# A change to a kernel

A Trainium2 kernel in raw Bass. Each change is traced through the code before it is run; then its result is given, and at the end why.

## The inputs

From the reference program:

~~~python
kernel_name = 'mk_lm_tower_d1_tok_ids512_r4_e95f8c'
~~~

The reference program's inputs, by name, type and shape:

~~~text
x: int32 [32, 512]
L0_tok_byte_emb: float32 [64, 128]
L0_tok_ngram_emb: float32 [6, 25000, 128]
L0_tok_ngram_gates: float32 [6]
L0_tok_W_enc: float32 [128, 256]
L0_tok_b_enc: float32 [128]
L0_attn_WQ: float32 [3, 4, 128, 32]
L0_attn_WK: float32 [3, 4, 128, 32]
L0_attn_WV: float32 [3, 4, 128, 32]
L0_attn_WG: float32 [3, 128, 128]
L0_attn_WO: float32 [3, 128, 128]
L0_attn_gn_w: float32 [3, 128]
L0_attn_gn_b: float32 [3, 128]
L0_attn_ln1_w: float32 [3, 128]
L0_attn_ln1_b: float32 [3, 128]
L0_attn_ln2_w: float32 [3, 128]
L0_attn_ln2_b: float32 [3, 128]
L0_attn_ffn_w1: float32 [3, 128, 512]
L0_attn_ffn_b1: float32 [3, 512]
L0_attn_ffn_w2: float32 [3, 512, 128]
L0_attn_ffn_b2: float32 [3, 128]
L0_ffn_W1: float32 [8, 128, 256]
L0_ffn_b1: float32 [8, 256]
L0_ffn_W2: float32 [8, 256, 128]
L0_ffn_b2: float32 [8, 128]
L0_ffn_Wg: float32 [128, 8]
L0_ffn_bg: float32 [8]
~~~

## The kernel

This version passes the check below. Parts that the changes do not touch are left out, as marked.

~~~python
from contextlib import ExitStack
import numpy as np
import concourse.bass as bass
from concourse import mybir
F32 = mybir.dt.float32
BF16 = mybir.dt.bfloat16
I32 = mybir.dt.int32
U32 = mybir.dt.uint32
ALU = mybir.AluOpType
ACT = mybir.ActivationFunctionType
AX_X = mybir.AxisListType.X
P = 128
S = 512
CH = S // P
H = 128
HEADS = 4
HD = H // HEADS
LAYERS = 3
FFN = 512
FB = FFN // P
VOCAB = 64
GRAMS = (3, 4, 5, 6, 7, 8)
NG = len(GRAMS)
HASHES = 25000
E = 8
EH = 256
EB = EH // P
DONE = 1 << 20
LATER_GATHERS = (7.05, 12.5, 21.34, 22.17, 59.24, 65.47, 86.1, 94.55, 101.98, 104.91, 113.22, 119.36)
SETUP_AT = {
    "pool sums": (31.5, 33, 34.5, 36),
    "pool rest": (39, 40),
    "dve front": (4, 7, 10, 13, 16, 19, 22, 25, 28, 31, 34),
    "dve middle": (38,),
    "dve back": (40, 41, 42),
    "dve layer1": (46, 50),
    "dve layer2": (60, 64),
}
FIRST_GATHERS = ((-15, -13.75, -12.5, -11.25, -10, -8.75, -7.5, -6.25, -5, -3.75, -2.5, -1.25), (-15, -13.75, -12.5, -11.25, -10, -8.75, -7.5, -6.25, -5, -3.75, -2.5, -1.25), (-15, -13.75, -12.5, -11.25, -10, -8.75, -7.5, -6.25, -5, -3.75, -2.5, -1.25), (-15, -13.75, -12.5, -11.25, -10, -8.75, -7.5, -6.25, -5, -3.75, -2.5, -1.25))
NEXT_GATHERS = ((30, 32.6, 35.2, 37.8, 40.4, 43, 45.6, 48.2, 50.8, 53.4, 56, 58.6), (30, 32.6, 35.2, 37.8, 40.4, 43, 45.6, 48.2, 50.8, 53.4, 56, 58.6), (30, 32.6, 35.2, 37.8, 40.4, 43, 45.6, 48.2, 50.8, 53.4, 56, 58.6), (30, 32.6, 35.2, 37.8, 40.4, 43, 45.6, 48.2, 50.8, 53.4, 56, 58.6))
LAGS = ((0.09, 11.97), (28.45, 40.29))
EARLY = ((-28.98, -2.51), (18.9, 32.82))
FIRST_UNIT = {
    "turn": (12.4, 18.4, 36.45, 56.1), "up": (15.8, 27, 44.4, 56.2), "down": (22.9, 32.4, 49.6),
    "up_weights": (9.9, 10, 31, 51.4), "copy_T": (11.4, 20.4, 37.4, 52.8), "relu": (16.4, 27.9, 48.4, 53),
    "normed": (7.4, 17.4, 31.4, 51), "biased": (16.4, 30, 45.9), "result": (24.4, 36.4, 50.9),
    "rows": (31.9, 43.8, 58.4)}
CLOSING = ((2.87, 3.04), (0.35, 0.57))
AT = {
    "pool rstd1": ((-145.21, 1.48, 0.25), (32.6, 0.79, 0.07), (-145.21, 1.48, 0.25), (32.6, 0.79, 0.07)),
    "pool rstd2": ((1.21, 3.35, 0.76), (2.66, 0.99, 0.49), (1.21, 3.35, 0.76), (2.66, 0.99, 0.49)),
    "act norm1_T": ((0.42, 1.94, -0.3), (1.29, 0, 3.24), (0.42, 1.94, -0.3), (1.29, 0, 3.24)),
    "act v": ((8.03, 5.59, 6.42), (5.29, 5.53, 6.08), (8.03, 5.59, 6.42), (5.29, 5.53, 6.08)),
    "act qkT": ((-12.08, 10.24, 7.54), (8.14, 11.51, 6.74), (-12.08, 10.24, 7.54), (8.14, 11.51, 6.74)),
    "act sq": ((19.47, 14.9, 15.77), (16.27, 16, 14.51), (19.47, 14.9, 15.77), (16.27, 16, 14.51)),
    "act ss1": ((27.41, 25.96, 26.16), (29.39, 27.01, 25.36), (27.41, 25.96, 26.16), (29.39, 27.01, 25.36)),
    "act xn2": ((0, 1.45, 0.68), (-131.63, -51.05, -27.12), (0, 1.45, 0.68), (-131.63, -51.05, -27.12)),
    "act norm2_T": ((-29.12, -39.86, -90.47), (2.18, 1.53, 1.85), (-29.12, -39.86, -90.47), (2.18, 1.53, 1.85)),
    "act gelu0": ((6.59, 7.37, 5.81), (6.54, 8.32, 4.78), (6.59, 7.37, 5.81), (6.54, 8.32, 4.78)),
    "act gelu1": ((-133.13, 4.16, -52.43), (-152.48, -86, 3.65), (-133.13, 4.16, -52.43), (-152.48, -86, 3.65)),
    "act ss2": ((11.78, 9.41, 96.5), (11.66, 10.23, 26.39), (11.78, 9.41, 96.5), (11.66, 10.23, 26.39)),
# ... lines 62 to 109 left out
FIRST_AT = {
# ... lines 111 to 158 left out
    "dve mom0": ((49.01,), (50.98,), (49.01,), (50.98,)),
    "dve x0": ((55.73,), (61.84,), (55.73,), (61.84,)),
    "dve row": ((3.29,), (3.34,), (3.29,), (3.34,)),
    "dve rn": ((18.99,), (12.1,), (18.99,), (12.1,)),
    "dve pick": ((45.26,), (46.24,), (45.26,), (46.24,)),
    "dve slot": ((62.46,), (66.06,), (62.46,), (66.06,)),
    "pe accT": ((23.67,), (25.55,), (23.67,), (25.55,)),
    "pe h0": ((40.43,), (42.85,), (40.43,), (42.85,)),
    "pe rT": ((23.68,), (32.7,), (23.68,), (32.7,)),
    "pe logits": ((43.09,), (43.68,), (43.09,), (43.68,)),
    "pe places": ((59.05,), (59.99,), (59.05,), (59.99,)),
}
TILE = 512
TC = TILE // P
SETS = 4
EARLY_ROUNDS = 2
SUB = 256
SC = SUB // P
EPS = 1e-5
ROW = H + 4
NORMS = 2 * LAYERS
OWN = NORMS - 1
APART = 0.35
WIDE = H + 1
LT_COLS = 4 * H + WIDE + FFN + FB * WIDE
EXPERT_COLS = EH + EB * H + EB + H
def columns(widths):
    at, out = 0, {}
    for name, width in widths:
        out[name] = slice(at, at + width)
        at += width
    return out, at
CONST, CONST_COLS = columns([
# ... lines 192 to 195 left out
PARAM, PARAM_COLS = columns([
# ... lines 197 to 199 left out
LW, _ = columns([("qk", 2 * H), ("v", H), ("g", H), ("o", WIDE), ("w1", FFN), ("w2", FB * WIDE)])
EW, _ = columns([("w1", EH), ("b1", EB), ("w2", EB * H), ("b2", H)])
UP_COLS = EH + EB
def constants(n_tokens):
# ... lines 204 to 213 left out
    sign = np.tile([-1.0, 1.0], half)
    cos, sin = np.repeat(np.cos(ang), 2, 1), np.repeat(np.sin(ang), 2, 1) * sign
    up = np.repeat(scale, 2, 1)[:, None, :] * decay[:, :, None]
    both = [(cos[:, None, :] * m, sin[:, None, :] * m) for m in (up, 1.0 / up)]
# ... lines 218 to 237 left out
def tower_program(nc, x, gram_table, layer_w, params, consts, expert_w, out):
    n_tokens = out.shape[0]
    batches = n_tokens // S
    pairs = batches // 2
    rows = n_tokens // P
    region = n_tokens + TILE
    tiles = n_tokens // SUB + E - 1
    units = -(-tiles // (2 * SETS)) * SETS
    early_tiles = 2 * SETS * EARLY_ROUNDS
    later = 2 * units + 2 * SETS - early_tiles
    assert later <= 80 and units >= 2 * SETS * EARLY_ROUNDS
    assert (n_tokens - 4 * S - E * (SUB - 1)) // SUB >= early_tiles
    slots = nc.dram_tensor("routed_rows", (E * region + TILE, ROW), F32, kind="Internal").ap()
    with ExitStack() as ctx:
        def sb(name, shape, dt=F32):
            return ctx.enter_context(nc.sbuf_tensor(name, shape, dt))
        def sem(name):
            return ctx.enter_context(nc.semaphore(name))
        def two(make, name, *a):
            return [make(f"{name}{s}", *a) for s in range(2)]
        def halves(name):
            return [[sem(f"{name}{st}_{h}") for h in range(2)] for st in range(2)]
# ... lines 260 to 274 left out
        def const(name):
            return con[:, CONST[name]]
        def param(name, k=None, width=1):
            a = par[:, PARAM[name]]
            return a if k is None else a[:, k * width:(k + 1) * width]
# ... lines 280 to 288 left out
        X = two(sb, "X", [P, CH, WIDE + 1])
# ... lines 290 to 302 left out
        V = two(sb, "V", [P, CH, H])
# ... lines 304 to 313 left out
        A = [hid[s][:, :, :, :].rearrange("p h (c x) (y q) -> p h c (x y) q", c=2, q=P) for s in range(2)]
# ... lines 315 to 323 left out
        top = two(sb, "top", [P, CH])
        picked = two(sb, "picked", [P, CH, E])
        pick_bf = two(sb, "pick_bf", [P, CH, E], BF16)
        place = two(sb, "place", [P, CH, E])
        slot_f = two(sb, "slot_f", [P, CH])
        slot = two(sb, "slot", [P, CH], U32)
        base = sb("base", [P, CH + 1, E])
        def lent(buf, at, shape, dt=F32):
            flat_buf = buf[:, :, :] if len(buf.shape) == 3 else buf[:, :, :, :].rearrange("p a c n -> p (a c) n")
            flat_buf = flat_buf.rearrange("p a n -> p (a n)")
            n = int(np.prod(shape))
            v = flat_buf[:, at:at + n]
            v = v if dt == buf.dtype else v.bitcast(dt)
            return v if len(shape) == 1 else v.rearrange("p (a n) -> p a n", a=shape[0])
        GP = NG * P
        PAIR = 2 * CH
        REST = rows - PAIR
        win = sb("win", [P, 8, rows])
        xf = lent(hid[0], 0, [P + 8])
        def hash_buffers(cols, make):
            n = cols.stop - cols.start
            f = [make(k, [NG, n]) for k in range(5)]
            return dict(cols=cols, n=n, hv=f[0], quot=f[1], limb=f[2:4], quot_i=f[4].bitcast(I32),
                        mod_i=[f[2].bitcast(I32), f[3].bitcast(I32), f[0].bitcast(I32)], lane=make(5, [4, n]))
        pair_hash = lent(hid[0], P + 8, [5 * NG + 4, PAIR])
        rest_hash = [lent(hid[1], 0, [NG, REST]), lent(hid[1], NG * REST, [NG, REST]), sb("rest_limb", [P, NG, REST])]
        spare_hash = lent(qm[1], 0, [2 * NG + 4, REST])
        hashes = [
            hash_buffers(slice(0, PAIR), lambda k, shape: pair_hash[:, k * NG:k * NG + shape[0], :]),
            hash_buffers(slice(PAIR, rows), lambda k, shape: (rest_hash[k][:, :, :] if k < 3
                         else spare_hash[:, (k - 3) * NG:(k - 3) * NG + shape[0], :]))]
        sched = sb("sched", [1, 2, early_tiles + later], I32)
# ... lines 356 to 380 left out
        psum = ctx.enter_context(nc.psum_tensor("psum", [P, 8, 512], F32))
        def bank(s, k):
            return psum[:, 4 * s + k, :]
        def unit_banks(it, j):
            if isinstance(it, int) and it == 0 and j < 2:
                return [bank(0, k) for k in ((0, 2, 0, 2), (0, 1, 0, 1))[j]]
            return [bank(j % 2, k) for k in range(4)]
        def chunks(ap):
            return ap.rearrange("p (c n) -> p c n", c=CH)
        s_con, s_par, s_lw, s_x = sem("con_loaded"), sem("par_loaded"), sem("lw_loaded"), sem("x_loaded")
        s_v = sem("vector_steps_done")
# ... lines 392 to 449 left out
        r_pos = two(sem, "places_in_psum")
        r_slot = two(sem, "slots_ready")
        r_done = two(sem, "rows_scattered")
        e_pad = sem("tile_ends_padded")
        def each_set(name):
            return [sem(f"{name}{j}") for j in range(SETS)]
# ... lines 456 to 468 left out
        def nth(it, per, k):
            return it * per + (k + 1)
        def tile_of(it, j, t):
            tile = it * 2 * SETS + (2 * j + t)
            return slice(tile, tile + 1) if isinstance(it, int) else bass.ds(tile, 1)
        def expert_of(eng, it, j, t):
            return eng.value_load(sched[0:1, 1, tile_of(it, j, t)], min_val=0, max_val=E - 1)
        def weights(ex, name, first=0, width=None):
            at = EW[name].start + first
            stop = EW[name].stop if width is None else at + width
            return ew[:, bass.ds(ex, 1), at:stop]
        def flat(ap):
            return ap.rearrange("p a n -> p (a n)")
        def expert_up(ex):
            return ew[:, bass.ds(ex, 1), 0:UP_COLS].rearrange("p a n -> p (a n)")
        def wait_apart(eng, signal, value, carrier):
            eng.wait_ge(signal, value)
            eng.sem_inc(carrier, 1)
        ATTEND, FEED = 29.8, 14.4
        FIRST, EMBED, ROUTE = 20, 70.6, 62
        def one_by_one(lag, *parts):
            start = lag
            for part, length in parts:
                for point in part:
                    yield start + point
                start += length
        def by_progress(*streams):
            at = [next(stream, DONE) for stream in streams]
            while min(at) < DONE:
                n = at.index(min(at))
                at[n] = next(streams[n], DONE)
        def sequences(s, h, attend, feed):
            for it in range(pairs):
                for l in range(LAYERS):
                    yield attend(it, s, l, h), ATTEND
                    yield feed(it, s, l, h), FEED
        def early(part, after=0):
            for point in part:
                yield after + APART * point
        def beside(s, h, embed, route):
            yield early(embed(0, s, h)), FIRST + ROUTE + LAGS[s][h] - EARLY[s][h]
            for it in range(pairs):
                if it + 1 < pairs:
                    yield embed(it + 1, s, h), EMBED
                    yield route(it, s, h), ROUTE if it + 2 < pairs else ROUTE + EMBED
                else:
                    yield early(route(it, s, h), CLOSING[s][h]), 0
        def spaced(part, name):
            for n, _ in enumerate(part):
                yield SETUP_AT[name][n]
        def main_program(embed, attend, feed, route, *others, setup=None, first_unit=None):
            streams = [(s, h, LAGS[s][h]) for s in range(2) for h in range(2)]
            by_progress(*[one_by_one(lag + FIRST, *sequences(s, h, attend, feed)) for s, h, lag in streams],
                        *[one_by_one(EARLY[s][h], *beside(s, h, embed, route)) for s, h, _ in streams],
                        *[one_by_one(EARLY[s][h], *other(s, h)) for s, h, _ in streams for other in others],
                        *([one_by_one(LAGS[0][0], (setup(), 0))] if setup else []),
                        *([one_by_one(FIRST + pairs * LAYERS * (ATTEND + FEED), (first_unit(), 0))] if first_unit else []))
        def at(name, it, s, h, l=0):
            if it == 0:
                return FIRST_AT[name][2 * s + h][l]
            return AT[name][2 * s + h][l]
        def half_chunks(h):
            return range(2 * h, 2 * h + 2)
        CS = [slice(2 * h, 2 * h + 2) for h in range(2)]
        TS = [slice(2 * h * P, (2 * h + 2) * P) for h in range(2)]
        def wide(ap):
            return ap[:, 0:2 * WIDE].rearrange("p (c n) -> p c n", n=WIDE)
        def bank_a(s, h):
            return bank(s, 2 * h)
        def bank_b(s, h):
            return bank(s, 2 * h + 1)
        @block.sync
        def _(sp):
            def pad_rows(at):
                sp.dma_start(slots[at, :].rearrange("(p c) w -> p c w", p=P), pad[:, :, :]).then_inc(e_pad, 16)
# ... lines 544 to 556 left out
            pad_rows(slice(E * region, E * region + SUB))
            for it in range(1, pairs):
                for s in range(2):
                    sp.wait_ge(hot[s], nth(it - 1, 2, 1))
                    sp.dma_start(xb[s][:, :], x[it * 2 + s:it * 2 + s + 1, :].partition_broadcast(P))\
                      .then_inc(x_in[s], 16)
            for s in range(2):
                sp.wait_ge(x_in[s], 16 * pairs)
            def load_rows(off, j, t):
                sp.dma_start(er[j][:, SC * t:SC * (t + 1), :],
                             slots[off, :].rearrange("(c p) w -> p c w", p=P)).then_inc(e_in[j], 16)
            def rows_of(it, j):
                for t in range(2):
                    off = sp.value_load(sched[0:1, 0, tile_of(it, j, t)], min_val=0, max_val=E * region)
                    load_rows(bass.ds(off, SUB), j, t)
            def next_rows(it, j):
                sp.wait_ge(e_hb, nth(it, SETS, j))
                rows_of(it + 1, j)
            for h in range(2):
                for s in range(2):
                    sp.wait_ge(acc_step[s][h], pairs * NG)
            for e in range(E):
                sp.dma_start(ew[:, e, :], expert_w[e]).then_inc(e_w, 16)
            sp.wait_ge(s_hash_f, FIRST_TILES)
            for s in range(2):
                sp.wait_ge(r_done[s], 16 * CH * (pairs - 2))
            for j in range(3):
                rows_of(0, j)
            sp.wait_ge(y_p[0], nth(pairs * LAYERS - 1, 2, 1))
            rows_of(0, 3)
            for j in range(3):
                next_rows(0, j)
            sp.wait_ge(s_hash_f, ENDS)
            for e in range(E):
                end = sp.value_load(pad_from[0:1, e:e + 1], min_val=0, max_val=E * region)
                pad_rows(bass.ds(end, SUB))
            next_rows(0, 3)
            for s in range(2):
                sp.wait_ge(r_done[s], 16 * CH * pairs)
            sp.wait_ge(e_pad, 16 * (E + 1))
            sp.wait_ge(s_hash_f, SCHEDULED)
            with sp.Fori(EARLY_ROUNDS - 1, units // SETS) as it:
                for j in range(SETS):
                    next_rows(it, j)
            for j in range(SETS):
                sp.wait_ge(e_in[j], (units // SETS + 1) * 32)
            sp.wait_ge(e_w, 16 * E)
        @block.gpsimd
        def _(pool):
            pool.memset(xi[:, :], 0).then_inc(s_p, 1)
            r24, r12 = pow(1 << 40, 1, HASHES), pow(1 << 20, 1, HASHES)
            for k, v in enumerate((r24, r12, -HASHES)):
# ... lines 609 to 613 left out
                def times(k):
                    return mult_i[:, k:k + 1].unsqueeze(2).to_broadcast([P, NG, b["n"]])
                def after(ins):
                    done[0] += 1
                    ins.then_inc(s_p, 1)
                    pool.wait_ge(s_p, done[0])
# ... lines 620 to 629 left out
            def mod_rest(b, ready):
                def times(k):
                    return mult_i[:, k:k + 1].unsqueeze(2).to_broadcast([P, NG, b["n"]])
                yield
                pool.wait_ge(s_hash_f, ready)
                done[0] += 1
                pool.tensor_tensor(b["quot_i"], b["quot_i"], times(2), ALU.mult).then_inc(s_p, 1)
                yield
                pool.wait_ge(s_p, done[0])
                pool.tensor_tensor(b["mod_i"][0], b["mod_i"][0], b["quot_i"], ALU.add).then_inc(s_hash_i, 1)
            for part in (mod_sum(hashes[0], PAIR_MOD), mod_rest(hashes[0], PAIR_QUOT)):
                for _ in part:
                    pass
            pool.wait_ge(s_hash_f, PAIR_IDX)
            def setup():
                yield from spaced(mod_sum(hashes[1], REST_MOD), "pool sums")
                yield from spaced(mod_rest(hashes[1], REST_QUOT), "pool rest")
            step = [0]
            def link(ins):
                step[0] += 1
                ins.then_inc(s_pool, 1)
                pool.wait_ge(s_pool, step[0])
            def gathered(it, s, h):
                for n in range(2 * NG):
                    yield (FIRST_GATHERS[2 * s + h], NEXT_GATHERS[2 * s + h], LATER_GATHERS)[min(it, 2)][n]
                    if n == 0 and it == 1:
                        pool.wait_ge(s_hash_f, REST_IDX)
                    if n == 0 and it:
                        pool.wait_ge(acc_step[s][h], it * NG)
                    g, c = n // 2, 2 * h + n % 2
                    at = (it * 2 + s) * CH + c
                    pool.indirect_dma_start(grams[s][:, g, c, :], None, gram_table,
                                            bass.IndirectOffsetOnAxis(ap=idx_all[:, g, at:at + 1], axis=0))\
                        .then_inc(g_done[s][h], 16)
            def gathers(s, h):
                for it in range(pairs):
                    yield gathered(it, s, h), (FIRST + LAGS[s][h] - EARLY[s][h], 72, 3 * (ATTEND + FEED))[min(it, 2)]
            def norm_rstd(it, s, k, h):
                pool.wait_ge(n_ss[s][h], nth(it, OWN, k))
                pool.tensor_tensor(rstd[s][:, CS[h]], ss[s][:, CS[h]], const("half")[:, 0:2], ALU.pow)\
                    .then_inc(n_rstd[s][h], 1)
            def rstd_in_place(ap):
                return pool.tensor_tensor(ap, ap, const("half")[:, 0:2].unsqueeze(2), ALU.pow)
            def embed(it, s, h):
                yield at("pool rstd0", it, s, h)
                pool.wait_ge(x0_mom[s], nth(it, 2, h))
                rstd_in_place(side_mom[s][:, CS[h], 1:2]).then_inc(x0_scale[s], 1)
                yield at("pool rstd", it, s, h)
                pool.wait_ge(x0_ss[s], nth(it, 2, h))
                pool.tensor_tensor(rstd0[s][:, CS[h]], ss0[s][:, CS[h]], const("half")[:, 0:2], ALU.pow)\
                    .then_inc(x0_r[s], 1)
            def attend(it, s, l, h):
                if l:
                    yield at("pool rstd1", it, s, h, l)
                    norm_rstd(it, s, 2 * l - 1, h)
                yield at("pool gr", it, s, h, l)
                n = CH * HEADS // 2
                c = slice(h * n, (h + 1) * n)
                pool.wait_ge(y_ms[s], nth(it * LAYERS + l, 2, h))
                pool.tensor_tensor(gr[s][:, c], ms[s][:, c], const("half")[:, 0:n], ALU.pow).then_inc(y_r[s], 1)
            def feed(it, s, l, h):
                yield at("pool rstd2", it, s, h, l)
                norm_rstd(it, s, 2 * l, h)
            def route(it, s, h):
                yield at("pool rstd_r", it, s, h)
                pool.wait_ge(r_mom[s], nth(it, 2, h))
                rstd_in_place(row[s][:, CS[h], H + 2:H + 3]).then_inc(r_scale[s], 1)
                yield at("pool scatter", it, s, h)
                pool.wait_ge(r_slot[s], nth(it, 2, h))
                for c in half_chunks(h):
                    pool.indirect_dma_start(slots, bass.IndirectOffsetOnAxis(ap=slot[s][:, c:c + 1], axis=0),
                                            row[s][:, c, :], None).then_inc(r_done[s], 16)
            def store_rows(j, count=TC):
                for c in range(count):
                    pool.indirect_dma_start(out, bass.IndirectOffsetOnAxis(ap=e_id[:, j, c:c + 1], axis=0),
                                            ey[j][:, c, :], None, bounds_check=n_tokens - 1, oob_is_err=False)\
                        .then_inc(e_out[j], 16)
            def first_unit():
                for j in range(3):
                    yield FIRST_UNIT["rows"][j]
                    pool.wait_ge(e_ys, nth(0, SETS, j + 2))
                    store_rows(j)
            main_program(embed, attend, feed, route, gathers, setup=setup, first_unit=first_unit)
            for s in range(2):
                for h in range(2):
                    pool.wait_ge(g_done[s][h], pairs * (16 * NG * 2))
            def rows_out(it, last=False):
                for j in range(SETS):
                    wait_apart(pool, e_ys, nth(it, SETS, j + 2), waits_passed)
                    store_rows(j, SC if last and j == SETS - 1 and tiles < 2 * units else TC)
            pool.wait_ge(e_ys, nth(0, SETS, SETS + 1))
            store_rows(SETS - 1)
# ... lines 722 to 724 left out
            for j in range(SETS):
                unused = TC - SC if j == SETS - 1 and tiles < 2 * units else 0
                pool.wait_ge(e_out[j], 16 * ((units // SETS) * TC - unused))
        @block.scalar
        def _(act):
            act.wait_ge(s_hash_T, 1)
            for part in (slice(0, PAIR), slice(PAIR, rows)):
                for n in range(2):
                    last = act.activation(win[:, 4 * n:4 * n + 4, part],
# ... lines 734 to 737 left out
            def embed(it, s, h):
                yield at("act accT", it, s, h)
                act.wait_ge(accT_p[s], nth(it, 2, h))
                act.activation(side_T[s][:, TS[h]], bank_b(s, h)[:, 0:2 * P], ACT.Copy).then_inc(accT_s[s], 1)
                yield at("act h0", it, s, h)
                act.wait_ge(h0_p[s], nth(it, 2, h))
                act.activation(h0[s][it % 2][:, CS[h], :], chunks(bank_b(s, h))[:, 0:2, :], ACT.Copy).then_inc(h0_s[s], 1)
                yield at("act ss0", it, s, h)
                act.wait_ge(x0_s[s], nth(it, 2, h))
                square_sums(ss0, squares0, X0, s, h, x0_ss[s])
            def square_sums(dst, scratch, src, s, h, ready):
                for c in half_chunks(h):
                    last = act.activation(scratch[s][:, c, :], src[s][:, c, 1:], ACT.Square, scale=float(H) ** -0.5,
                                          accum_out=dst[s][:, c:c + 1])
                last.then_inc(ready, 1)
            def norm_apply(s, h, src, scale):
                for c in half_chunks(h):
                    last = act.activation(xn[s][:, c, :], src[s][:, c, 1:WIDE], ACT.Copy, scale=scale[s][:, c:c + 1])
                last.then_inc(n_out[s][h], 1)
            def norm_T(it, s, k, h, src, w, b):
                act.wait_ge(xT_p[s][h], nth(it, NORMS, k))
                act.activation(xT[s][:, TS[h]], src[:, 0:2 * P], ACT.Identity, bias=b, scale=w).then_inc(xT_s[s][h], 1)
# ... lines 760 to 807 left out
            def route(it, s, h):
                yield at("act rT", it, s, h)
                act.wait_ge(rT_p[s], nth(it, 2, h))
                act.activation(side_T[s][:, TS[h]], bank_b(s, h)[:, 0:2 * P], ACT.Copy).then_inc(rT_s[s], 1)
            def copy_T(it, j):
                act.wait_ge(e_T, nth(it, SETS, j))
                act.activation(exT[j][:, :], unit_banks(it, j)[0], ACT.Copy).then_inc(e_xT, 1)
            def relu(it, j, blocks=range(EB)):
                for b in blocks:
                    act.wait_ge(e_hp, nth(it, SETS * EB, EB * j + b))
                    for t in range(2):
                        c = slice(SUB * t, SUB * (t + 1))
                        last = act.activation(eh[j][:, b, c], unit_banks(it, j)[1 + b][:, c], ACT.Relu,
                                              bias=up_w[j % 2][t][:, EH + b:EH + b + 1])
                    last.then_inc(e_hs, 1)
            def up_weights(it, j):
                if not (isinstance(it, int) and it == 0 and j < 2):
                    act.wait_ge(e_hs, nth(it, SETS * EB, EB * (j - 2) + EB - 1))
                for t in range(2):
                    ex = expert_of(act, it, j, t)
                    last = act.activation(up_w[j % 2][t], expert_up(ex), ACT.Copy)
                last.then_inc(e_up, 1)
            def first_unit():
                yield FIRST_UNIT["up_weights"][0]
                act.wait_ge(s_hash_f, FIRST_TILES)
                act.wait_ge(e_w, 16 * E)
                act.wait_ge(y_p[0], nth(pairs * LAYERS - 1, 2, 1))
                up_weights(0, 0)
                yield FIRST_UNIT["up_weights"][1]
# ... lines 837 to 859 left out
            def units_of(it, last_early=False):
                relu(it, 0)
                copy_T(it, 2)
                up_weights(it, 2)
                relu(it, 1)
                copy_T(it, 3)
                up_weights(it, 3)
                relu(it, 2)
                copy_T(it + 1, 0)
                if last_early:
                    act.wait_ge(s_hash_f, SCHEDULED)
                up_weights(it + 1, 0)
                relu(it, 3)
                copy_T(it + 1, 1)
                up_weights(it + 1, 1)
            for it in range(1, EARLY_ROUNDS):
                units_of(it, last_early=it == EARLY_ROUNDS - 1)
            with act.Fori(EARLY_ROUNDS, units // SETS) as it:
                units_of(it)
        @block.vector
        def _(dve):
            step = [0]
            def link(ins):
                step[0] += 1
                ins.then_inc(s_v, 1)
                dve.wait_ge(s_v, step[0])
# ... lines 886 to 888 left out
            def hash_front(b):
                hv, quot, quot_i, lane, limb, mod_i = (b[k] for k in ("hv", "quot", "quot_i", "lane", "limb", "mod_i"))
                def byte(j):
                    return win[:, j, b["cols"]]
# ... lines 893 to 924 left out
                dve.tensor_copy(mod_i[2], hv).then_inc(s_hash_f, 1)
            def hash_middle(b, sums):
                yield
                dve.wait_ge(s_hash_i, sums)
                link(dve.tensor_copy(b["quot"], b["mod_i"][0]))
                dve.tensor_scalar(b["quot_i"], b["quot"], 1.0 / HASHES, None, ALU.mult).then_inc(s_hash_f, 1)
            def hash_back(b, sums):
                hv, quot, n = b["hv"], b["quot"], b["n"]
                yield
                dve.wait_ge(s_hash_i, sums)
                link(dve.tensor_copy(hv, b["mod_i"][0]))
                link(dve.tensor_scalar(quot, hv, 0.0, float(HASHES), ALU.is_lt, ALU.mult))
# ... lines 937 to 946 left out
            def at_once(*parts):
                for part in parts:
                    for _ in part:
                        pass
# ... lines 951 to 956 left out
            def split_pemb():
                rest = pemb[:, :]
                for n in range(3):
                    link(dve.tensor_copy(pemb_part[:, n, :], rest))
                    if n < 2:
                        link(dve.tensor_tensor(pemb_rest[:, :], rest, pemb_part[:, n, :], ALU.subtract))
                        rest = pemb_rest[:, :]
                for n, rows in enumerate((slice(0, VOCAB), slice(VOCAB, P))):
                    dve.tensor_copy(pemb_bf[rows, 0, :], pemb_part[rows, n, :])
                dve.tensor_copy(pemb_bf[0:VOCAB, 1, :], pemb_part[0:VOCAB, 2, :])
                link(dve.memset(pemb_bf[VOCAB:P, 1, :], 0.0))
            split_pemb()
            dve.tensor_copy(before_bf[:, :], const("before"))
# ... lines 970 to 977 left out
            def centred(w):
                link(dve.tensor_reduce(w[:, :, 0:1], w[:, :, 1:], axis=AX_X, op=ALU.add))
                link(dve.tensor_scalar(w[:, :, 0:1], w[:, :, 0:1], 1.0 / H, None, ALU.mult))
                link(dve.tensor_tensor(w[:, :, 1:], w[:, :, 1:], w[:, :, 0:1].to_broadcast([P, w.shape[1], H]), ALU.subtract))
# ... lines 982 to 1000 left out
            def centre(l):
                yield
                wv = lw[:, l, LW["v"]].rearrange("p (n d) -> p n d", d=HD)
                link(dve.tensor_reduce(vmean[:, :], wv, axis=AX_X, op=ALU.add))
                link(dve.tensor_scalar(lw[:, l, LW["o"]], lw[:, l, LW["o"]], 0.5, None, ALU.mult))
                centred(lw[:, l, LW["o"]].unsqueeze(1))
                yield
                centred(lw[:, l, LW["w2"]].rearrange("p (f n) -> p f n", f=FB))
                link(dve.scalar_tensor_tensor(wv, vmean[:, :].unsqueeze(2).to_broadcast([P, HEADS, HD]),
                                              -1.0 / HD, wv, ALU.mult, ALU.add))
# ... lines 1011 to 1014 left out
            def centred_layer(l):
                yield from centre(l)
                dve.sem_inc(s_hash_f, 1)
            def setup():
                yield from spaced(hash_front(hashes[1]), "dve front")
                yield from spaced(hash_middle(hashes[1], 3), "dve middle")
                yield from spaced(hash_back(hashes[1], 4), "dve back")
                yield from spaced(centred_layer(1), "dve layer1")
                yield from spaced(centred_layer(2), "dve layer2")
            def norm_apply(s, h, src, scale):
                dve.tensor_tensor(xn[s][:, CS[h], :], src[s][:, CS[h], 1:WIDE],
                                  scale[s][:, CS[h]].unsqueeze(2).to_broadcast([P, 2, H]), ALU.mult).then_inc(n_out[s][h], 1)
            def side_norm(s, h, src, moments, ready):
                for c in half_chunks(h):
                    last = dve.bn_stats(side_stats[s][:, c, :], src[:, c, :])
                link(last)
                for c in half_chunks(h):
                    last = dve.bn_aggr(moments[:, c, :], side_stats[s][:, c, :])
                link(last)
                dve.tensor_scalar(moments[:, CS[h], 1:2], moments[:, CS[h], 1:2], EPS, None, ALU.add).then_inc(ready, 1)
            def side_norm_apply(s, h, src, moments, dst):
                for c in half_chunks(h):
                    last = dve.tensor_scalar(dst[:, c, :], src[:, c, :], moments[:, c, 0:1], moments[:, c, 1:2],
                                             ALU.subtract, ALU.mult)
                return last
# ... lines 1040 to 1115 left out
            def feed(it, s, l, h):
                k = it * LAYERS + l
                cs = CS[h]
                yield at("dve x", it, s, h, l)
                dve.wait_ge(ff_p[s], nth(k, 2, h))
                dve.wait_ge(y1_s[s], nth(k, 2, h))
                dve.tensor_tensor(X[s][:, cs, 0:WIDE], wide(bank_a(s, h)), Y1[s][:, cs, 0:WIDE], ALU.add).then_inc(x_s[s], 1)
            tile_no = con[0:1, CONST["tile"]][:, 0:later]
            def running_sum(counts):
                link(dve.tensor_copy(cum[0:1, 0:1], counts[:, 0:1]))
                for e in range(1, E):
                    link(dve.tensor_tensor(cum[0:1, e:e + 1], cum[0:1, e - 1:e], counts[:, e:e + 1], ALU.add))
            def full_tiles(dst, extra):
                link(dve.tensor_tensor(cnt[0:1, 0, :], base[0:1, 0, :], con[0:1, CONST["region"]], ALU.subtract))
                link(dve.tensor_scalar(cnt_i[0:1, 0, :], cnt[0:1, 0, :], float(extra), None, ALU.add))
                link(dve.tensor_scalar(cnt_i[0:1, 0, :], cnt_i[0:1, 0, :], SUB.bit_length() - 1, None,
                                       ALU.logical_shift_right))
                link(dve.tensor_copy(cnt[0:1, dst, :], cnt_i[0:1, 0, :]))
# ... lines 1134 to 1154 left out
            def route(it, s, h):
# ... lines 1156 to 1171 left out
                def each(a):
                    return a.unsqueeze(2).to_broadcast([P, 2, E])
# ... lines 1174 to 1198 left out
                link(dve.tensor_scalar(slot[s][:, cs], slot_f[s][:, cs], 0.0, None, ALU.add))
                dve.tensor_copy(slot_f[s][:, cs], slot[s][:, cs]).then_inc(r_slot[s], 1)
                if it == pairs - 3 and s == 1 and h == 1:
                    first_tiles()
            def tiles_left():
                full_tiles(1, SUB - 1)
                link(dve.tensor_tensor(cnt[0:1, 2, :], cnt[0:1, 1, :], taken[0:1, 0:E], ALU.subtract))
                running_sum(cnt[0:1, 2, :])
                link(dve.tensor_tensor(cnt[0:1, 3, :], cnt[0:1, 1, :], taken[0:1, 1:E + 1], ALU.subtract))
            def tiles_before():
                link(dve.tensor_tensor(past, cum[0:1, :].unsqueeze(1).to_broadcast([1, later, E]),
                                       tile_no.unsqueeze(2).to_broadcast([1, later, E]), ALU.is_le))
                link(dve.tensor_reduce(tiled[0:1, 0, :], past, axis=AX_X, op=ALU.add))
                link(dve.tensor_tensor(pastn, past,
                                       cnt[0:1, 3, :].unsqueeze(1).to_broadcast([1, later, E]), ALU.mult))
                link(dve.tensor_reduce(tiled[0:1, 1, :], pastn, axis=AX_X, op=ALU.add))
            def schedule():
                link(dve.tensor_tensor(tiled[0:1, 2, :], tile_no, tiled[0:1, 1, :], ALU.subtract))
                link(dve.tensor_scalar(tiled[0:1, 2, :], tiled[0:1, 2, :], taken[0:1, 0:1], None, ALU.add))
                link(dve.tensor_scalar(tiled[0:1, 2, :], tiled[0:1, 2, :], float(SUB), None, ALU.mult))
                link(dve.scalar_tensor_tensor(tiled[0:1, 2, :], tiled[0:1, 0, :], float(region), tiled[0:1, 2, :],
                                              ALU.mult, ALU.add))
                link(dve.tensor_scalar(sched[0:1, 0, early_tiles:], tiled[0:1, 2, :], float(E * region), None, ALU.min))
                dve.tensor_scalar(sched[0:1, 1, early_tiles:], tiled[0:1, 0, :], float(E - 1), None, ALU.min).then_inc(s_hash_f, 1)
            def normed(it, j):
                dve.wait_ge(e_in[j], (it + 1) * 32)
                for c in range(TC):
                    last = dve.tensor_scalar(exn[j][:, c, :], er[j][:, c, 0:H], er[j][:, c, H + 1:H + 2],
                                             er[j][:, c, H + 2:H + 3], ALU.subtract, ALU.mult)
                last.then_inc(e_xn, 1)
            def biased(it, j, first=False):
                ex = [expert_of(dve, it, j, t) for t in range(2)]
                if first:
                    dve.wait_ge(e_w, 16 * E)
                else:
                    dve.wait_ge(e_ys, nth(it - 1, SETS, j + 2))
                for t in range(2):
                    c = slice(SC * t, SC * (t + 1))
                    dve.tensor_tensor(ehb[j][:, c, :], er[j][:, c, 0:H],
                                      weights(ex[t], "b2").to_broadcast([P, SC, H]), ALU.add)
                dve.tensor_copy(e_id_in[:, j, :].unsqueeze(2), er[j][:, :, H:H + 1].bitcast(U32)).then_inc(e_hb, 1)
            def result(it, j, first=False):
                dve.wait_ge(e_yp, nth(it, SETS, j))
                dve.wait_ge(e_hb, nth(it, SETS, j))
                if not first:
                    wait_apart(dve, e_out[j], it * (16 * TC), waits_passed)
                dve.tensor_copy(e_id[:, j, :], e_id_in[:, j, :])
                dve.tensor_tensor(ey[j][:, :, :], chunks(unit_banks(it, j)[3]), ehb[j][:, :, :], ALU.add).then_inc(e_ys, 1)
            def tiles_of(it):
                for j in range(SETS):
                    if j == 0:
                        normed(it, SETS - 1)
                    else:
                        normed(it + 1, j - 1)
                    result(it, j)
                    if j < 2:
                        biased(it, j + 2)
                    else:
                        biased(it + 1, j - 2)
            def first_unit():
                dve.sem_inc(e_ys, 2)
                yield FIRST_UNIT["normed"][0]
                dve.wait_ge(xT_p[0][1], pairs * NORMS)
                normed(0, 0)
                yield FIRST_UNIT["biased"][0]
                dve.wait_ge(s_hash_f, FIRST_TILES)
                biased(0, 0, first=True)
                yield FIRST_UNIT["normed"][1]
                normed(0, 1)
                yield FIRST_UNIT["result"][0]
                result(0, 0, first=True)
                yield FIRST_UNIT["biased"][1]
                biased(0, 1, first=True)
                yield FIRST_UNIT["normed"][2]
                normed(0, 2)
                yield FIRST_UNIT["result"][1]
                result(0, 1, first=True)
                yield FIRST_UNIT["biased"][2]
                biased(0, 2, first=True)
                yield FIRST_UNIT["result"][2]
                result(0, 2, first=True)
                yield FIRST_UNIT["normed"][3]
                normed(0, 3)
            main_program(embed, attend, feed, route, setup=setup, first_unit=first_unit)
            dve.tensor_scalar(pad_from[0:1, :], base[0:1, 0, :], 0.0, None, ALU.add).then_inc(s_hash_f, 1)
            biased(0, 3, first=True)
            normed(1, 0)
            result(0, 3, first=True)
            tiles_left()
            biased(1, 0)
            normed(1, 1)
            tiles_before()
            biased(1, 1)
            schedule()
            normed(1, 2)
            dve.wait_ge(s_hash_f, SCHEDULED)
            for it in range(1, EARLY_ROUNDS):
                tiles_of(it)
            with dve.Fori(EARLY_ROUNDS, units // SETS) as it:
                tiles_of(it)
        @block.tensor
        def _(pe):
            def mm(dst, lhsT, rhs, start=True, stop=True):
                return pe.matmul(dst, lhsT, rhs, start=start, stop=stop)
            pe.wait_ge(s_hash_f, BYTES_CAST)
            for w in range(8):
                last = pe.transpose(bank(1, 2 + w // 4)[:, (w % 4) * P:(w % 4) * P + P], xf[:, w:w + P], eye)
            last.then_inc(s_hash_T, 1)
            pe.wait_ge(s_par, 16)
            mm(psum[0:VOCAB, 2, 0:H], param("byte_emb"), param("enc_byte"))
            mm(psum[VOCAB:P, 2, 0:H], param("byte_emb"), param("enc_byte")).then_inc(s_hash_T, 1)
            pe.wait_ge(s_gate_t, 2)
            pe.wait_ge(s_con, 32)
            pe.wait_ge(s_hash_f, FIRST_SETUP)
            def transposes(dst, src, cs):
                for c in cs:
                    last = pe.transpose(dst[:, c * P:(c + 1) * P], src[:, c, :], eye)
                return last
            def half_transposes(dst, src, h):
                for c in half_chunks(h):
                    last = pe.transpose(dst[:, (c % 2) * P:(c % 2 + 1) * P], src[:, c, :], eye)
                return last
            def norm_T(it, s, k, h, dst):
                pe.wait_ge(n_out[s][h], nth(it, NORMS, k))
                half_transposes(dst, xn[s], h).then_inc(xT_p[s][h], 1)
            def chunk(c):
                return slice(c * P, (c + 1) * P)
# ... lines 1326 to 1342 left out
            def attend(it, s, l, h):
# ... lines 1344 to 1347 left out
                yield at("pe proj", it, s, h, l)
                if it == 0 and l:
                    pe.wait_ge(s_hash_f, (FIRST_SETUP, SETUP_1, SETUP_2)[l])
                pe.wait_ge(xT_s[s][h], nth(it, NORMS, 2 * l))
                if l == 1 and it:
                    pe.wait_ge(r_pk[s], nth(it - 1, 2, h))
                if l == 2 and it + 1 < pairs:
                    pe.wait_ge(accT_s[s], nth(it + 1, 2, h))
                for c in half_chunks(h):
# ... lines 1357 to 1408 left out
            def feed(it, s, l, h):
# ... lines 1410 to 1416 left out
                for f in range(FB):
                    if f == 2:
                        if l == 0 and it:
                            pe.wait_ge(rT_s[s], nth(it - 1, 2, h))
                        if l == 1 and it:
                            pe.wait_ge(r_slot[s], nth(it - 1, 2, h))
                        if l == 2 and it + 1 < pairs:
                            pe.wait_ge(h0_s[s], nth(it + 1, 2, h))
                    last = mm((a, b)[f // 2][:, (f % 2) * 2 * P:(f % 2 + 1) * 2 * P], w1[:, chunk(f)], xT[s][:, TS[h]])
                    if f % 2:
                        last.then_inc(f_p[s], 1)
                for f in range(FB):
# ... lines 1429 to 1431 left out
                    for i in range(2):
                        mm(wide(a)[:, i, :], hid[s][:, h, f, chunk(i)], w2[:, f, :], f == 0 and i == 0, False)
                for i in range(2):
                    last = mm(wide(a)[:, i, :], three_bf[:, :], bias2[:, l * WIDE:(l + 1) * WIDE], False, i == 1)
                last.then_inc(ff_p[s], 1)
            def route(it, s, h):
                k, b = (it + 1) * LAYERS, bank_b(s, h)
                yield at("pe rT", it, s, h)
                pe.wait_ge(r_n[s], nth(it, 2, h))
                if it + 1 < pairs:
                    pe.wait_ge(sc_s[s], nth(k, 4, 2 * h + 1))
                half_transposes(b, side_n[s], h).then_inc(rT_p[s], 1)
                yield at("pe logits", it, s, h)
                pe.wait_ge(rT_s[s], nth(it, 2, h))
                if it + 1 < pairs:
                    pe.wait_ge(f_s[s], nth(k, 4, 2 * h + 1))
                for c in half_chunks(h):
# ... lines 1449 to 1451 left out
                pe.wait_ge(r_pk[s], nth(it, 2, h))
                if it + 1 < pairs:
                    pe.wait_ge(sc_s[s], nth(k + 1, 4, 2 * h + 1))
                p = pick_bf[s][:, CS[h], :].rearrange("p c e -> p (c e)")
                mm(b[:, 0:2 * E], before_bf[:, :], p)
                mm(b[:, 2 * E:4 * E], ones_bf[:, :], p).then_inc(r_pos[s], 1)
            def turn(it, j):
                pe.wait_ge(e_xn, nth(it, SETS, j))
                if isinstance(it, int) and it == 0 and 1 <= j <= 2:
                    pe.wait_ge(e_hs, nth(0, EB, EB * (j - 1)) + EB - 1)
                transposes(unit_banks(it, j)[0], exn[j], range(TC)).then_inc(e_T, 1)
            def up(it, j, blocks=range(EB)):
                pe.wait_ge(e_xT, nth(it, SETS, j))
                pe.wait_ge(e_up, nth(it, SETS, j))
                for b in blocks:
                    for t in range(2):
                        c = slice(SUB * t, SUB * (t + 1))
                        last = mm(unit_banks(it, j)[1 + b][:, c], up_w[j % 2][t][:, chunk(b)], exT[j][:, c])
                    last.then_inc(e_hp, 1)
            def experts(it, j):
                return [expert_of(pe, it, j, t) for t in range(2)]
            def down(it, j, ex=None):
                ex = ex or experts(it, j)
                pe.wait_ge(e_hs, nth(it, SETS * EB, EB * j + EB - 1))
                pe.wait_ge(e_ys, nth(it, SETS, j))
                for c in range(TC):
                    for b in range(EB):
                        last = mm(unit_banks(it, j)[3][:, chunk(c)], eh[j][:, b, chunk(c)],
                                  flat(weights(ex[c // SC], "w2", b * H, H)), b == 0, b == EB - 1)
                last.then_inc(e_yp, 1)
            def first_unit():
# ... lines 1483 to 1487 left out
                first = experts(0, 0)
                pe.wait_ge(x_s[0], nth(pairs * LAYERS - 1, 2, 1))
                up(0, 0)
                second = experts(0, 1)
                yield FIRST_UNIT["turn"][1]
                turn(0, 1)
                yield FIRST_UNIT["down"][0]
                down(0, 0, first)
                yield FIRST_UNIT["up"][1]
                pe.wait_ge(r_slot[0], nth(pairs - 1, 2, 0))
                up(0, 1)
                yield FIRST_UNIT["down"][1]
                down(0, 1, second)
                yield FIRST_UNIT["turn"][2]
                turn(0, 2)
                yield FIRST_UNIT["up"][2]
                third = experts(0, 2)
                pe.wait_ge(e_ys, nth(0, SETS, 3))
                up(0, 2)
                yield FIRST_UNIT["down"][2]
                pe.wait_ge(r_slot[0], nth(pairs - 1, 2, 1))
                down(0, 2, third)
                yield FIRST_UNIT["turn"][3]
                turn(0, 3)
                yield FIRST_UNIT["up"][3]
                up(0, 3)
            main_program(embed, attend, feed, route, first_unit=first_unit)
            turn(1, 0)
            down(0, 3)
            turn(1, 1)
            def units_of(it):
                up(it, 0)
                turn(it, 2)
                up(it, 1)
                down(it, 0)
                turn(it, 3)
                up(it, 2)
                down(it, 1)
                turn(it + 1, 0)
                up(it, 3)
                down(it, 2)
                turn(it + 1, 1)
                down(it, 3)
            for it in range(1, EARLY_ROUNDS):
                units_of(it)
            pe.wait_ge(s_hash_f, SCHEDULED)
            with pe.Fori(EARLY_ROUNDS, units // SETS) as it:
                units_of(it)
def packed(inputs):
    a = {k: np.asarray(v) for k, v in inputs.items()}
    def t(name):
        return a["L0_attn_" + name]
    def heads(w):
        return w.transpose(0, 2, 1, 3).reshape(LAYERS, H, H)
    def col(v):
        return v.reshape(-1, P).T
    def widened(w):
        return np.concatenate([np.zeros_like(w[..., :1]), w], -1)
    def rep(v):
        return np.broadcast_to(v.reshape(1, -1), (P, v.size))
# ... lines 1548 to 1564 left out
def kernel(**inputs):
    import concourse.bacc as bacc
    from concourse.bass_utils import run_bass_kernel_spmd
    nc = bacc.Bacc("TRN2", target_bir_lowering=False, num_devices=1)
    batches = np.shape(inputs["x"])[0]
    arrays = {k: np.ascontiguousarray(v) for k, v in packed(inputs).items()}
    args = [nc.dram_tensor(k, v.shape, mybir.dt.from_np(v.dtype), kind="ExternalInput").ap()
            for k, v in arrays.items()]
    out = nc.dram_tensor("out", (batches * S, H), F32, kind="ExternalOutput").ap()
    tower_program(nc, *args, out)
    r = run_bass_kernel_spmd(nc, [arrays], core_ids=[0])
    return r.results[0]["out"].reshape(batches, S, H)
~~~

## The check

Each version is built for the chip and then run in the instruction-level simulator with its race detector on. The run must end, and the outputs must be finite and agree with the reference within bounds. A version can fail by a data race, a semaphore race, a deadlock, NaN or inf, wrong values, a read of memory that it has not written, or a refusal by the build. The simulator fills memory that was never written with NaN and refuses most reads of bytes that still belong to an earlier tile. The race detector takes semaphore waits and drains, with what follows from them, as order. Queue order serves between TensorE's matmuls and transposes, except in the row-tile case below; on another engine it does not order a compute instruction's write after an earlier compute instruction's read, whatever the distance. It also counts as data races, when nothing orders them, two engines on one PSUM bank and 32-partition quadrant, reads included; two matmuls from different row tiles of one tiling mode into one bank and quadrant; and two Pool instructions in which different Q7 cores both read or both write the same 16 partitions, the cores being counted from each operand's start partition. A wait on an engine's compute instruction covers its earlier compute instructions. Most reads of SBUF or PSUM bytes last written under another tensor's name are refused, padding included.

## Change 1, to the kernel above

~~~diff
--- before.py
+++ after.py
@@ -28,22 +28,22 @@
 DONE = 1 << 20
 LATER_GATHERS = (7.05, 12.5, 21.34, 22.17, 59.24, 65.47, 86.1, 94.55, 101.98, 104.91, 113.22, 119.36)
 SETUP_AT = {
-    "pool sums": (31.5, 33, 34.5, 36),
-    "pool rest": (39, 40),
-    "dve front": (4, 7, 10, 13, 16, 19, 22, 25, 28, 31, 34),
-    "dve middle": (38,),
-    "dve back": (40, 41, 42),
+    "pool sums": (38.1, 38.2, 38.3, 38.4),
+    "pool rest": (45.2, 45.3),
+    "dve front": (-30, -29.5, -29, -25, -24, -9, -8, -7, -6, -5, -4),
+    "dve middle": (42.2,),
+    "dve back": (50, 51, 52),
     "dve layer1": (46, 50),
     "dve layer2": (60, 64),
 }
 FIRST_GATHERS = ((-15, -13.75, -12.5, -11.25, -10, -8.75, -7.5, -6.25, -5, -3.75, -2.5, -1.25), (-15, -13.75, -12.5, -11.25, -10, -8.75, -7.5, -6.25, -5, -3.75, -2.5, -1.25), (-15, -13.75, -12.5, -11.25, -10, -8.75, -7.5, -6.25, -5, -3.75, -2.5, -1.25), (-15, -13.75, -12.5, -11.25, -10, -8.75, -7.5, -6.25, -5, -3.75, -2.5, -1.25))
-NEXT_GATHERS = ((30, 32.6, 35.2, 37.8, 40.4, 43, 45.6, 48.2, 50.8, 53.4, 56, 58.6), (30, 32.6, 35.2, 37.8, 40.4, 43, 45.6, 48.2, 50.8, 53.4, 56, 58.6), (30, 32.6, 35.2, 37.8, 40.4, 43, 45.6, 48.2, 50.8, 53.4, 56, 58.6), (30, 32.6, 35.2, 37.8, 40.4, 43, 45.6, 48.2, 50.8, 53.4, 56, 58.6))
+NEXT_GATHERS = ((11.6, 13.1, 14.6, 16.1, 17.6, 19.1, 20.6, 22.1, 23.6, 25.1, 26.6, 28.1), (15, 16.6, 18.2, 19.8, 21.4, 23, 24.6, 26.2, 27.8, 29.4, 31, 32.6), (13.55, 15.25, 16.95, 18.65, 20.35, 22.05, 23.75, 25.45, 27.15, 28.85, 30.55, 32.25), (17.7, 19.7, 21.7, 23.7, 25.7, 27.7, 29.7, 31.7, 33.7, 35.7, 37.7, 39.7))
 LAGS = ((0.09, 11.97), (28.45, 40.29))
 EARLY = ((-28.98, -2.51), (18.9, 32.82))
 FIRST_UNIT = {
     "turn": (12.4, 18.4, 36.45, 56.1), "up": (15.8, 27, 44.4, 56.2), "down": (22.9, 32.4, 49.6),
     "up_weights": (9.9, 10, 31, 51.4), "copy_T": (11.4, 20.4, 37.4, 52.8), "relu": (16.4, 27.9, 48.4, 53),
-    "normed": (7.4, 17.4, 31.4, 51), "biased": (16.4, 30, 45.9), "result": (24.4, 36.4, 50.9),
+    "normed": (7.4, 17.4, 31.4, 51, 57.4), "biased": (16.4, 30, 45.9), "result": (24.4, 36.4, 50.9),
     "rows": (31.9, 43.8, 58.4)}
 CLOSING = ((2.87, 3.04), (0.35, 0.57))
 AT = {
@@ -171,7 +171,7 @@
 TILE = 512
 TC = TILE // P
 SETS = 4
-EARLY_ROUNDS = 2
+EARLY_ROUNDS = 3
 SUB = 256
 SC = SUB // P
 EPS = 1e-5
@@ -336,7 +336,7 @@
             v = v if dt == buf.dtype else v.bitcast(dt)
             return v if len(shape) == 1 else v.rearrange("p (a n) -> p a n", a=shape[0])
         GP = NG * P
-        PAIR = 2 * CH
+        PAIR = 4 * CH
         REST = rows - PAIR
         win = sb("win", [P, 8, rows])
         xf = lent(hid[0], 0, [P + 8])
@@ -584,13 +584,15 @@
                 rows_of(0, j)
             sp.wait_ge(y_p[0], nth(pairs * LAYERS - 1, 2, 1))
             rows_of(0, 3)
-            for j in range(3):
+            for j in range(SETS):
                 next_rows(0, j)
             sp.wait_ge(s_hash_f, ENDS)
             for e in range(E):
                 end = sp.value_load(pad_from[0:1, e:e + 1], min_val=0, max_val=E * region)
                 pad_rows(bass.ds(end, SUB))
-            next_rows(0, 3)
+            for it in range(1, EARLY_ROUNDS - 1):
+                for j in range(SETS):
+                    next_rows(it, j)
             for s in range(2):
                 sp.wait_ge(r_done[s], 16 * CH * pairs)
             sp.wait_ge(e_pad, 16 * (E + 1))
@@ -652,7 +654,7 @@
             def gathered(it, s, h):
                 for n in range(2 * NG):
                     yield (FIRST_GATHERS[2 * s + h], NEXT_GATHERS[2 * s + h], LATER_GATHERS)[min(it, 2)][n]
-                    if n == 0 and it == 1:
+                    if n == 0 and it == 2:
                         pool.wait_ge(s_hash_f, REST_IDX)
                     if n == 0 and it:
                         pool.wait_ge(acc_step[s][h], it * NG)
@@ -1244,8 +1246,10 @@
                     wait_apart(dve, e_out[j], it * (16 * TC), waits_passed)
                 dve.tensor_copy(e_id[:, j, :], e_id_in[:, j, :])
                 dve.tensor_tensor(ey[j][:, :, :], chunks(unit_banks(it, j)[3]), ehb[j][:, :, :], ALU.add).then_inc(e_ys, 1)
-            def tiles_of(it):
+            def tiles_of(it, between=(None,) * SETS):
                 for j in range(SETS):
+                    if between[j]:
+                        between[j]()
                     if j == 0:
                         normed(it, SETS - 1)
                     else:
@@ -1279,20 +1283,19 @@
                 result(0, 2, first=True)
                 yield FIRST_UNIT["normed"][3]
                 normed(0, 3)
+                yield FIRST_UNIT["normed"][4]
+                normed(1, 0)
             main_program(embed, attend, feed, route, setup=setup, first_unit=first_unit)
             dve.tensor_scalar(pad_from[0:1, :], base[0:1, 0, :], 0.0, None, ALU.add).then_inc(s_hash_f, 1)
             biased(0, 3, first=True)
-            normed(1, 0)
             result(0, 3, first=True)
-            tiles_left()
+            normed(1, 1)
             biased(1, 0)
-            normed(1, 1)
-            tiles_before()
+            normed(1, 2)
             biased(1, 1)
-            schedule()
-            normed(1, 2)
+            tiles_of(1, between=(None, tiles_left, tiles_before, schedule))
             dve.wait_ge(s_hash_f, SCHEDULED)
-            for it in range(1, EARLY_ROUNDS):
+            for it in range(2, EARLY_ROUNDS):
                 tiles_of(it)
             with dve.Fori(EARLY_ROUNDS, units // SETS) as it:
                 tiles_of(it)
@@ -1512,8 +1515,8 @@
                 yield FIRST_UNIT["up"][3]
                 up(0, 3)
             main_program(embed, attend, feed, route, first_unit=first_unit)
+            down(0, 3)
             turn(1, 0)
-            down(0, 3)
             turn(1, 1)
             def units_of(it):
                 up(it, 0)
~~~

### Trace

1. Hunks in order.
 - `SETUP_AT`, `NEXT_GATHERS` and `FIRST_UNIT["normed"]`: emission points. They touch the hash of `hashes[1]` (`hid[1]`, `qm[1]`, `rest_limb`), the gathers into `grams`, and one new point, 57.4.
 - `EARLY_ROUNDS` 2 to 3: `early_tiles`, `later`, `sched`, and the loop bounds on SP, ACT, DVE and PE.
 - `PAIR` 2*CH to 4*CH: hash column split 16/rest, sizes of `pair_hash`, `rest_hash`, `spare_hash`.
 - SP: `next_rows(0, 3)` moves before the `ENDS` wait; new `next_rows(1, j)` after the pads.
 - Pool: the `REST_IDX` wait moves from it == 1 to it == 2.
 - DVE: `tiles_of` takes callbacks; `normed(1, 0)` moves into `first_unit`; `tiles_left`, `tiles_before`, `schedule` run inside `tiles_of(1)`.
 - PE: `down(0, 3)` now precedes `turn(1, 0)`.

2. Sizes. `xf[:, w:w + P]` transposed and split into columns 0..rows points to rows = 128, n_tokens = 16384, batches = 32, pairs = 16; this is inferred. tiles = 64+7 = 71 and units = 9*4 = 36. early_tiles = 24 and later = 72+8-24 = 56, at most 80. units 36 >= 24. (16384-2048-2040)//256 = 48 >= 24. The asserts hold. `sched` stays 24+56 = 80 wide, which is tiles of rounds 0..9.

3. Hash buffers. `pair_hash` takes 34*16 = 544 columns from 136, ending at 680; the old one ended at 408. `hid[0]` holds at least 2*FB*256 = 2048 columns by its use in `feed`. REST = 112: `hid[1]` needs 2*6*112 = 1344 and `qm[1]` needs 16*112 = 1792, both smaller than the passing 1440 and 1920. Space closes.

4. Do gathers of it == 1 read indices not yet made? `at = (it*2+s)*CH + c` has maximum (2+1)*4+3 = 15 at it 1, inside columns 0..15 of `hashes[0]`, and Pool has passed `PAIR_IDX`. it 2 begins at column 16, and all four streams wait `REST_IDX` at n == 0 there. Buffer reuse keeps `acc_step[s][h] >= it*NG`. No stale index.

5. Can the earlier gathers block Pool? Stream (0,0) starts it 1 at 20.09+11.6 = 31.69; its embed(0) ends near -28.98+0.35*60, about -8. Stream (1,1) starts at 60.29+17.7 = 77.99 with embed(0) ending near 54. The `acc_step` producers are emitted earlier. The `REST_IDX` wait falls at about 20.09+72+7.05 = 99, whereas Pool's rest work is emitted at 45.4. No cycle.

6. Cross-waits of the rest hash. DVE front goes -29.9 to -3.9, Pool sums 38.2 to 38.5, DVE middle 42.3, Pool rest 45.3 and 45.4, DVE back 50.1 to 52.1. Each consumer follows its producer. `setup` is one sequential generator, so layer1, with point 46, is still emitted after back: the increments of `s_hash_f` keep their order REST_MOD, REST_QUOT, REST_IDX, SETUP_1, SETUP_2. Layer 1 of stream (0,0) begins at 20.09+44.2 = 64.3, and PE waits `SETUP_1`. That closes.

7. Does the late back part collide with attention on s = 1? Attend (1,0) starts at 48.45. Back now ends at 52.1, formerly 42.1. Pool's last use of `qm[1]` (`quot_i`) is acknowledged through `s_hash_i` before back. The printed back lines name `hv`, `quot`, `n` and `b["mod_i"][0]`, with `hv` and `quot` in `hid[1]`. The first write of `hid[1]` by attention comes after projection; for it > 0 the `act v` points are around 5 to 8 after the start, which would be 54 and later here. The writers of `qm` and `A` stand in left-out lines, so this remains the open risk; nothing printed shows an overlap.

8. Front at -30 reads `win` columns 16..127 written by ACT. ACT writes both parts before its main part; the wait sits in left-out lines of the front or the setup before it. Nothing printed contradicts it.

9. SP early rounds. `next_rows(0, 3)` waits e_hb >= 4, from `biased(0, 3)`, which DVE issues after the `ENDS` increment without needing pads. `next_rows(1, j)` waits e_hb 5..8 and loads tiles 16..23, below 24, so `FIRST_TILES` covers their schedule. Those are full tiles from pairs 0..13, covered by the `r_done` wait of 16*CH*14; at least 48 such tiles exist. Pads and later scatters lie beyond them. The Fori runs it 2..8 and loads rounds 3..9; e_in ends at 10*32 = 320, equal to (9+1)*32.

10. Who reads scheduled tiles 24 and up, and when?
 - DVE `tiles_of(1)` calls `biased(2, 0)` and `biased(2, 1)`, tiles 16..19. `schedule` writes columns 24 and up, disjoint. `biased(3, 0)` occurs in `tiles_of(2)`, after the `SCHEDULED` wait.
 - ACT: it 1 loads weights for round 2 only; it 2 has `last_early` true and waits before `up_weights(3, 0)`.
 - PE: its 1 and 2 are unrolled before the wait.
 All closed.

11. DVE order at the seam. `normed(1, 0)` needs e_in[0] >= 64, from `next_rows(0, 0)` after e_hb 1; SP reaches it after `rows_of(0, 3)`. `exn[0]` was read by `turn(0, 0)`, before `down(0, 0)` on PE, and `result(0, 0)` waited e_yp >= 1. The same holds for `exn[1]` and `exn[2]`, whose results precede `normed(1, 1)` and `normed(1, 2)`. `normed(1, 3)` follows `result(0, 3)`. e_xn counts stay 5, 6, 7, 8. `result(1, 0)` waits e_out[0] >= 64, which Pool's `store_rows(0)` gives.

12. Could `tiles_left` inside `tiles_of(1)` use changed data? `base` is final after `main_program`; all steps are linked, and `taken` is written by left-out `first_tiles`. `cum` from `tiles_left` (j = 1) feeds `tiles_before` (j = 2), then `tiled` feeds `schedule` (j = 3). Between them only expert buffers are written by name. Where `past` and `tiled` lie is left out. SP, ACT and PE need `SCHEDULED` only for round 3 or its approach: `result(1, 3)` needs `down(1, 3)`, before the PE wait; ACT's wait comes late in its round 2. No deadlock.

13. PE swap. `down(0, 3)` waits e_hs >= 8 (relu(0,3)) and e_ys >= 4 (result(0,1)). If ACT placed `copy_T(1, 0)` ahead of `relu(0, 3)`, it would wait for `turn(1, 0)` behind `down(0, 3)`, a cycle. The ACT order is left out; `FIRST_UNIT["relu"]` has a fourth point, 53, after `copy_T`'s fourth, 52.8, which indicates that relu(0,3) is inside `first_unit`, ahead of any round 1 copy. Bank (0,0), written by `turn(1, 0)`, was last read by `copy_T(0, 2)`, waited in `up(0, 2)`. The swap is sound on that reading.

14. Weighing. All printed counts, tile ranges and waits agree with three early rounds and a four-batch-wide... more exactly a sixteen-column first hash. The riskiest access is the later use of `hid[1]` by the rest hash beside attention on s = 1, emitted on DVE at 52.1, ahead of the attention weights; second is the PE swap, closed by the relu point. The forecast is a pass.

Verdict before the run: it passes the check (chance of passing: 75 in 100).

### Result

The version failed with a data race.

~~~text
PsumBankConflict: PSUM bank conflict (core 0): PE WRITE(psum) and the earlier DVE READ(psum) both use PSUM bank 7, partitions 0-31, and nothing orders them: the earlier instruction is DVE instruction #5331 and engine PE is only synchronized with DVE instructions through #5324.
Prior Instruction I-22685 : DVE TensorTensor wait:S[vector_steps_done]>=1466 out=[dt.float32@place1_set+16:[[32, 128], [1, 16]]] in=[dt.float32@psum_set+3584:[[4096, 128], [1, 16]], dt.float32@base_set+16:[[40, 128], [1, 16]]] op=AluOpType.add  update:S[vector_steps_done]++1
Current Instruction I-37800 :  PE Matmult out=[dt.float32@psum_set+3584:[[4096, 128], [1, 128]]] in=[dt.float32@both_grams_set:R[PE_tmp_37798][[6144, 128], [1, 128]], dt.float32@hid1_set+1024:[[2048, 128], [1, 128]]] start_tensor_calc=True stop_tensor_calc=False tile_size=(128, 128) tile_position=(0, 0) 
~~~

## Trying a fix

The message pairs DVE #5331, which reads 16 columns of PSUM bank 7 into `place1` and adds `base`, with a later PE matmul into bank 7. The first is `route` of s = 1, h = 1, since `bank_b(1, 1)` is bank 7. The second fits `down(0, 3)`, whose output is `unit_banks(0, 3)[3]`. PE is ordered only through #5324.

`down(0, 3)` waits `e_hs` >= 8 and `e_ys` >= 4; neither names that route. Before, `turn(1, 0)` stood ahead and waited `e_xn` >= 5 from `normed(1, 0)`, after DVE's `main_program`. The PE swap removed that wait; point 57.4 likely puts `normed(1, 0)` before the read, so swapping back would probably not suffice.

PE needs the last route's `r_slot[1]`, as `down(0, 2)` already takes `r_slot[0]`. A wait before `down(0, 3)` keeps both moves.

~~~diff
--- before.py
+++ after.py
@@ -1516,4 +1516,5 @@
                 up(0, 3)
             main_program(embed, attend, feed, route, first_unit=first_unit)
+            pe.wait_ge(r_slot[1], nth(pairs - 1, 2, 1))
             down(0, 3)
             turn(1, 0)
~~~

The `r_slot[1]` increment ends each route on DVE, so the count 2 * `pairs` covers #5331 before bank 7 is written. No cycle appears: PE issues the last route's matmuls in `main_program`, and `normed(1, 0)` needs only rows that SP loads after `biased(0, 0)`. `turn(1, 0)` regains its order after that route too. The remaining risk is a hidden fault in later rounds, where `past` and `tiled` may share left-out buffers; a pass is likelier. Chance of passing: 83 in 100.

The patched version passed the check.

The run confirms that the wait cures this fault; swapping back was not tried, and the patched version was not run on a chip. The increment follows the place read and later slot steps, of which two are printed, so `down(0, 3)` waits for those as well. "likely puts `normed(1, 0)` before the read" rests on left-out points. "ends each route" has one exception: `first_tiles()` follows in pair `pairs - 3`.

## Why change 1 failed

The deciding rule is in the message and the Trainium skill's PSUM page: TensorE and VectorE must be ordered per bank and quadrant. Formerly the order came from `turn(1, 0)`, ahead of `down(0, 3)`, and from where DVE issued the `normed(1, 0)` that it waits for: after `main_program`, so after every route. By that page, an overlap on a chip raises `PSUM_COLLISION` and corrupts reads; an early write could also replace the places. How often the two would overlap on a chip was not measured.

The trace in hindsight. Step 13 went wrong. It tested the swap for a deadlock cycle and for "Bank (0,0), written by `turn(1, 0)`", then said "The swap is sound on that reading". It did not ask which bank `down(0, 3)` writes, who read it last, or what order the old first line supplied. Step 14 repeated this by calling the swap "closed by the relu point", which is a deadlock argument only.

The printed lines pointed to the gap. Units 0, 1 and 2 use only the banks of s = 0 (0 to 3), `turn(0, 3)` uses bank 4 and `up(0, 3)` banks 5 and 6, so `down(0, 3)` is the unit phase's first write to bank 7. No printed wait before it asks `r_slot[1]` for its last route; those in `feed` reach only the route of pair `it - 1`.

Step 11 recounted `e_xn` correctly but missed that count 5, now raised inside `main_program`, need no longer mean that all routes were issued. Step 10's "it 1 loads weights for round 2 only" is false too: `units_of(1)` on ACT also loads those of round 1's units 2 and 3. Their tiles are early ones, so that step's conclusion stands. The recounted sizes, tile ranges and `e_in` total hold.

To carry over. When a step moves ahead of another, or the producer of its semaphore moves earlier, list what the old wait also covered. Then, for each PSUM bank and quadrant that the moved step touches, find a remaining order, direct or through other waits, after the last access by another engine.
